# A change to a kernel

A Trainium2 kernel in raw Bass for eight cores. Each change is traced through the code before it is run; then its result is given, and at the end why.

## The inputs

The reference program's inputs, by name, type and shape, before any split over the cores:

~~~text
x: float32 [2, 512, 512]
ctx_2048: float32 [2, 1024, 512]
pos_BxS2: int32 [2, 1024]
itok_BxS_4096_4607: int32 [2, 512]
L0_xattn_Wq: float32 [2048, 512]
L0_xattn_Wk: float32 [512, 512]
L0_xattn_Wv: float32 [512, 512]
L0_xattn_Wo: float32 [512, 2048]
L0_xattn_q_norm_w: float32 [128]
L0_xattn_k_norm_w: float32 [128]
L0_ffn_gate_w: float32 [8, 512]
L0_ffn_w1: float32 [8, 352, 512]
L0_ffn_w2: float32 [8, 512, 352]
L0_ffn_w3: float32 [8, 352, 512]
L0_ffn_sw1: float32 [352, 512]
L0_ffn_sw2: float32 [512, 352]
L0_ffn_sw3: float32 [352, 512]
L0_ffn_expert_bias: float32 [8]
~~~

## The kernel

This version passes the check below. Parts that the changes do not touch are left out, as marked.

~~~python
from contextlib import ExitStack
import numpy as np
from concourse import mybir
F32, F32R, BF16, I32 = mybir.dt.float32, mybir.dt.float32r, mybir.dt.bfloat16, mybir.dt.int32
ACT, ALU, AX = mybir.ActivationFunctionType, mybir.AluOpType, mybir.AxisListType
CORES = 8
P = 128
B, S, D = 2, 512, 512
CTX = 1024
H, KVH, HD = 16, 4, 128
REP = H // KVH
DC = D // P
XB, CB = S // P, CTX // P
KT = XB + CB
KEYS = CTX + S
CHUNK = 512
KC = KEYS // CHUNK
PER_CHUNK = CHUNK // P
SCALE = 1.0 / float(np.sqrt(np.float32(HD)))
RMS_EPS, LN_EPS = 1e-6, 1e-5
HALF = HD // 2
E, TOP_K, F = 8, 2, 352
NF = -(-F // P)
FP = NF * P
W_EXP = 2 * DC * FP + NF * D
OWN = 3
X_TILES = (OWN, KT - 3, KT - 2, KT - 1)
C_TILES = tuple(i for i in range(KT) if i not in X_TILES)
LAST = KT - 1
SLOT = {i: (2 if i in (OWN, LAST) else i % 2 if i < OWN else (i - 1) % 2) for i in range(KT)}
BEFORE = {i: max((j for j in range(i) if SLOT[j] == SLOT[i]), default=None) for i in range(KT)}
PROJ = [
    ("k", 0), ("k", 1), ("v", 0), ("v", 1), ("k", 2), ("k", 3), ("v", 2), ("v", 3), ("q", 0), ("v", 4), ("k", 4),
    ("k", 5), ("v", 5), ("k", 6), ("k", 7), ("v", 6), ("q", 1), ("k", 8), ("v", 7), ("q", 2), ("v", 8), ("k", 9),
    ("q", 3), ("k", 10), ("k", 11), ("v", 9), ("v", 10), ("v", 11),
]
UNIT = {}
for _p in PROJ:
    if _p[0] != "v":
        UNIT[_p] = len(UNIT)
NU = len(UNIT)
FIRST_MAXIMA = [((0, 4), (h, h + 1)) for h in range(REP)] + [((4, 8), (h, h + 1)) for h in range(REP)] + [
    (tiles, heads) for tiles in ((8, 10), (10, KT)) for heads in ((0, 2), (2, 4))]
NMAX = KC * REP
assert len(FIRST_MAXIMA) == NMAX
X_FREE = 8
MAXIMA_IN = (2, 2, 1, 2, 0, 1, 2, 2)
MAXIMA = {kt: tuple(range(sum(MAXIMA_IN[:kt]), sum(MAXIMA_IN[:kt + 1]))) for kt in range(KT)}
STEPS = KVH * KT
RING = 3
ANGLE_PARTS = (slice(0, 2), slice(2, 6), slice(6, KT))
WARM_UP = 9
KEEP_WARM = 11
KEEP_WARM_COPY = 2
SW_PIECES = 2 * DC + NF
SW_AT = {(1, 9): 0, (1, 10): 1, (1, 11): 8, (2, 9): 2, (2, 10): 3, (2, 11): 4,
         (3, 1): 5, (3, 2): 6, (3, 3): 7, (3, 5): 9, (3, 7): 10}
SW_ORDER = [SW_AT[at] for at in sorted(SW_AT)]
SW_AFTER = {n: -(-(n + 1) * FP // (2 * REP * P)) if n < 2 * DC else 0 for n in range(SW_PIECES)}
assert sorted(SW_ORDER) == list(range(SW_PIECES))
assert all(g >= SW_AFTER[n] for (g, kt), n in SW_AT.items())
OUT_AT = 3
VEC_SHIFT = ((6, 7, 11), (5, 7, 11), (5, 7, 11), (3, 5, 7, 9))
VEC_STEPS = tuple(g * KT + kt for g in range(KVH) for kt in VEC_SHIFT[g])
MAX_SPREAD = 10
assert min(VEC_SHIFT[0]) >= 5 and all(min(v) >= 2 for v in VEC_SHIFT)
HALVES = tuple(slice(j * D // 2, (j + 1) * D // 2) for j in range(2))
LAST_OUT = tuple((h, slice(0, D), h) for h in range(REP - 1)) + ((REP - 1, HALVES[0], 6), (REP - 1, HALVES[1], 3))
def two_pi_parts():
    left, parts = 2 * np.pi, []
    for _ in range(3):
        e = np.floor(np.log2(left)) - 7
        part = np.floor(left / 2.0 ** e) * 2.0 ** e
        parts.append(float(part))
        left -= part
    return parts + [float(np.float32(left))]
ANGLE_STEPS = 4 + len(two_pi_parts())
def max_part(g, k):
    if g == 0:
        return FIRST_MAXIMA[k]
    c, h = divmod(k, REP)
    return (c * PER_CHUNK, (c + 1) * PER_CHUNK), (h, h + 1)
def max_bank(j):
    return 1 if j < X_FREE else j % 2
def used_count(s):
    g, kt = divmod(s, KT)
    return (KT - 1) * g + max(kt, 1)
def build(nc, x, ctxt, pos, wk, wv, wq, wo, normw, inv_freq, ident, wexp, sw13, sw2, gate, expert_bias, before, out):
    with ExitStack() as top:
        def sem(name):
            return top.enter_context(nc.semaphore(name))
        def sb(name, shape, dt=F32):
            return top.enter_context(nc.sbuf_tensor(name, shape, dt))
        def overlaid(name, shape):
            with nc.sbuf_tensor(name + "_plain", shape, F32) as plain:
                pass
            with nc.sbuf_tensor(name + "_16", shape[:-1] + [2 * shape[-1]], BF16) as short:
                pass
            return plain, sb(name, shape, F32R), short
        KV_G = 4 * KEYS
        kv_plain, kv, kv_16 = overlaid("kv", [P, KVH, KV_G])
# ... lines 102 to 110 left out
        earlier = sb("earlier", [P, E, E])
# ... lines 112 to 133 left out
        WORK = 22912
        work_plain, work, work_16 = overlaid("work", [P, WORK])
        def part(at, n, dt=F32):
            if dt == BF16:
                return work_16[:, 2 * at:2 * (at + n)]
            return (work if dt == F32R else work_plain)[:, at:at + n]
        W = DC * 512
# ... lines 141 to 149 left out
        A_EXPERT_END = at
# ... lines 151 to 179 left out
        acc = part(at, 2 * 512).rearrange("p (j k) -> p j k", j=2)
# ... lines 181 to 189 left out
        W_OUT = REP * D
# ... lines 191 to 194 left out
        EXPERT_AFTER = [-1, -1] + [(2 * W_OUT + (e + 1) * W_EXP // 2 - 1) // KV_G for e in range(E - 2)]
# ... lines 196 to 224 left out
        banks = top.enter_context(nc.psum_tensor("banks", [P, 8, 512], F32))
        ps_p, ps_t, ps_x = [banks[:, j] for j in (0, 1, 4, 5)], [banks[:, j] for j in (2, 3)], banks[:, 6]
        ps_s, ps_acc, ps_o, ps_gr, ps_m = [banks[:, j] for j in range(RING)], banks[:, 3], banks[:, 4], banks[:, 5], \
# ... lines 228 to 248 left out
        wv_low = [sem(f"wv_low{j}") for j in range(2)]
        wq_low = [sem(f"wq_low{j}") for j in range(2)]
        stat_done, mv_done, vare_done, rstd_done = sem("stat_done"), sem("mv_done"), sem("vare_done"), sem("rstd_done")
        xn_done, x_turned = sem("xn_done"), sem("x_turned")
        unit_mm, v_mm = sem("unit_mm"), sem("v_mm")
        kn_copied, squared, rms_eps, rms_done = sem("kn_copied"), sem("squared"), sem("rms_eps"), sem("rms_done")
        direct_done, rot_done = sem("direct_done"), sem("rot_done")
        unit_turned, k_high, k_low, v_high, v_low = (
            sem("unit_turned"), sem("k_high"), sem("k_low"), sem("v_high"), sem("v_low"))
        max_mm, max_done, max_joined, diagm_done = sem("max_mm"), sem("max_done"), sem("max_joined"), sem("diagm_done")
        s_mm, p_done, ph_done, pl_done, pv_mm = sem("s_mm"), sem("p_done"), sem("ph_done"), sem("pl_done"), sem("pv_mm")
        acc_done, sums_mm, inv_done = sem("acc_done"), sem("sums_mm"), sem("inv_done")
        part_sums = sem("part_sums")
        max_spread, max_copied, lowered = sem("max_spread"), sem("max_copied"), sem("lowered")
        sw_high_done, sw_low_done = sem("sw_high_done"), sem("sw_low_done")
        xt_high_done, xt_low_done = sem("xt_high_done"), sem("xt_low_done")
        hs_turned, hs_high_done, hs_low_done = sem("hs_turned"), sem("hs_high_done"), sem("hs_low_done")
        o_copied, out_mm = sem("o_copied"), sem("out_mm")
        x_added, xt_turned, xt_copied, gated, scored = (
            sem("x_added"), sem("xt_turned"), sem("xt_copied"), sem("gated"), sem("scored"))
        scores_scaled, hs_padded = sem("scores_scaled"), sem("hs_padded")
        picking, weighed, wb_mm = sem("picking"), sem("weighed"), sem("wb_mm")
        weight_split, diag_high_done, diag_low_done = sem("weight_split"), sem("diag_high_done"), sem("diag_low_done")
        diag_low_rest = sem("diag_low_rest")
        xe_done, up_mm, silu_done, h_done, down_mm, y_added = (
            sem("xe_done"), sem("up_mm"), sem("silu_done"), sem("h_done"), sem("down_mm"), sem("y_added"))
        def per_head(ap):
            return ap.rearrange("p (h d) -> p h d", d=HD)
        def tile_of(kind, i):
            if kind == "k":
                cols = slice(i * P, (i + 1) * P)
                return kh[:, :, cols], kl[:, :, cols]
            return per_head(q[:, i, 0]), per_head(q[:, i, 1])
        def diagonal(eng, dst, values, n):
            return eng.tensor_tensor(
                dst, idt[:, :].rearrange("p (h k) -> p h k", h=1).broadcast_to([P, n, P]),
                values.rearrange("p (h k) -> p h k", k=1).broadcast_to([P, n, P]), ALU.mult)
        def sw_piece(n):
            if n < 2 * DC:
                return tuple(w[:, n // DC, n % DC] for w in (sws, sw_high, sw_low))
            n -= 2 * DC
            return sw2s[:, n], sw2_high[n], sw2_low[:, n]
        def sums_of(ps):
            return ps.rearrange("p (h k) -> p h k", k=P)[:, :, 0:1].rearrange("p h a -> p (h a)")
        def bank(kind, i):
            return ps_p[PROJ.index((kind, i)) % len(ps_p)]
        def table(kind, i):
            return tabs[:, 2 if kind == "q" else i % 2]
        def tables_made(kind, i):
            return OWN + 2 if kind == "q" else i + 1 + (i > OWN)
        with nc.Block() as block:
            @block.sync
            def _(sp):
                def load_c(j):
                    if j >= 2:
                        sp.wait_ge(st_low, C_TILES[j - 2] + 1)
                    sp.dma_start(craw[:, j % 2], ctxt[j]).then_inc(c_loaded[j % 2], 16)
                def load_wq(g):
                    if g < 2:
                        for done, pieces in ((w_low, DC),) if g == 0 else ((wv_low[0], DC // 2), (wv_low[1], DC // 2)):
                            sp.wait_ge(done, pieces)
                    else:
                        for done in wq_low:
                            sp.wait_ge(done, DC // 2 * (g - 1))
                    sp.dma_start(wraw[g % 2], wq[g]).then_inc(wq_loaded[g % 2], 16)
# ... lines 314 to 343 left out
                for g in range(2):
                    sp.dma_start(wos[:, g], wo[g]).then_inc(wo_loaded[g], 16)
                sp.wait_ge(unit_turned, NU)
                sp.wait_ge(squared, REP * NU)
                sp.wait_ge(x_turned, XB)
                sp.dma_start(sws[:, :, :, :], sw13).then_inc(sw_loaded, 16)
# ... lines 350 to 353 left out
                for j, cols in enumerate(HALVES):
                    sp.wait_ge(y_added, j + 2)
                    sp.dma_start(out[:, cols], xres[:, cols]).then_inc(stored, 16)
                sp.wait_ge(stored, 16 * len(HALVES))
            @block.tensor
            def _(pe):
                def project(kind, i, first=0, last=DC):
                    n = PROJ.index((kind, i))
                    tile = OWN if kind == "q" else i
# ... lines 363 to 400 left out
                def turn(kind, i):
# ... lines 402 to 404 left out
                    if u >= 2:
                        pe.wait_ge(k_low, u - 1)
                    pe.wait_ge(direct_done, u + 1)
                    pe.wait_ge(rot_done, u + 1)
# ... lines 409 to 415 left out
                def turn_x(m):
                    if m == 0:
                        pe.wait_ge(idt_loaded, 16)
                    pe.wait_ge(xn_done, m + 1)
                    if m:
                        pe.wait_ge(st_low, X_TILES[m - 1] + 1)
                    for c in range(DC):
                        cols = slice(c * P, (c + 1) * P)
                        mm = pe.transpose(ps_x[:, cols], xring[:, m % 2, cols], idt[:, :])
                    mm.then_inc(x_turned, 1)
                def maxima(g, k):
                    j = NMAX * g + k
                    (first, last), heads = max_part(g, k)
                    pe.wait_ge(k_high, max(UNIT["k", last - 1], UNIT["q", g]) + 1)
                    if j == X_FREE:
                        pe.wait_ge(st_low, KT)
                    elif j:
                        pe.wait_ge(max_done, j if j < X_FREE else j - 1)
                    n = (last - first) * P
                    for h in range(*heads):
                        at = (h - heads[0]) * n
                        mm = pe.matmul(ps_m[max_bank(j)][:, at:at + n], q[:, g, 0, h * P:(h + 1) * P],
                                       kh[:, g, first * P:last * P], start=True, stop=True)
                    mm.then_inc(max_mm, 1)
                def scores(s):
                    g, kt = divmod(s, KT)
                    if s == 0:
                        pe.wait_ge(kn_copied, REP * NU)
                        pe.wait_ge(k_low, UNIT["q", 0] + 1)
                    elif s == 1:
                        pe.wait_ge(v_low, KT - 2)
                    elif s == 2:
                        pe.wait_ge(k_low, NU - 1)
                    else:
                        pe.wait_ge(k_low, NU)
                        pe.wait_ge(ph_done, s - RING + 1)
                    keys = slice(kt * P, (kt + 1) * P)
                    pe.matmul(ps_s[s % RING], kh[:, g, keys], q[:, g, 0], start=True, stop=False)
                    pe.matmul(ps_s[s % RING], kl[:, g, keys], q[:, g, 0], start=False, stop=False)
                    mm = pe.matmul(ps_s[s % RING], kh[:, g, keys], q[:, g, 1], start=False, stop=s in VEC_STEPS)
                    if s in VEC_STEPS:
                        mm.then_inc(s_mm, 1)
                def shift(s):
                    g = s // KT
                    if s in VEC_STEPS:
                        return
                    pe.wait_ge(diagm_done, g + 1)
                    pe.matmul(ps_s[s % RING], minus[:, :], diagm[:, g % 2], start=False, stop=True).then_inc(s_mm, 1)
                def spread_maxima(g):
                    pe.wait_ge(diagm_done, g + 1)
                    if g == 0:
                        pe.wait_ge(v_low, KT)
                    elif g == 1:
                        pe.wait_ge(max_copied, 1)
                    else:
                        pe.wait_ge(x_added, REP * (g - 1))
                    pe.matmul(ps_gr, minus[:, :], diagm[:, g % 2], start=True, stop=True).then_inc(max_spread, 1)
                def values(s):
                    g, kt = divmod(s, KT)
                    keys = slice(kt * P, (kt + 1) * P)
                    if kt == 0:
                        if g:
                            pe.wait_ge(o_copied, g)
                        else:
                            pe.wait_ge(v_low, KT - 1)
                    elif s == KT - 1:
                        pe.wait_ge(v_low, KT)
                    pe.wait_ge(ph_done, s + 1)
                    pe.matmul(ps_o, vh[:, g, keys], ph[:, s % RING], start=(kt == 0), stop=False)
                    pe.matmul(ps_o, vl[:, g, keys], ph[:, s % RING], start=False, stop=False)
                    pe.wait_ge(pl_done, s + 1)
                    pe.matmul(ps_o, vh[:, g, keys], pl[:, s % RING], start=False, stop=(kt == KT - 1)).then_inc(pv_mm, 1)
                def sums(g):
                    pe.wait_ge(acc_done, (KT - 1) * (g + 1) - (g == KVH - 1))
                    if g < KVH - 1:
                        pe.wait_ge(max_copied, g + 2)
                    if 0 < g < KVH - 1:
                        pe.wait_ge(x_added, REP * g)
                    for h in range(REP):
                        cols = slice(h * P, (h + 1) * P)
                        mm = pe.matmul(ps_sums[g][:, cols], acc[:, g % 2, cols], ones[:, :], start=True, stop=True)
                    mm.then_inc(sums_mm, 1)
                def last_sums():
                    pe.wait_ge(p_done, STEPS)
                    for h in range(REP):
                        cols = slice(h * P, (h + 1) * P)
                        mm = pe.matmul(ps_m[1][:, cols], p[:, (STEPS - 1) % RING, cols], ones[:, :],
                                       start=True, stop=True)
                    mm.then_inc(sums_mm, 1)
                def project_out(g, h):
                    pe.wait_ge(wo_loaded[g % 2], 16 * (g // 2 + 1))
                    pe.wait_ge(o_copied, g + 1)
                    pe.wait_ge(inv_done, g + 1)
                    if g or h:
                        pe.wait_ge(x_added, REP * g + h)
                    pe.matmul(ps_gr, oraw[:, h * P:(h + 1) * P], wos[:, g % 2, h], start=True, stop=True)\
                        .then_inc(out_mm, 1)
                def project_out_last():
                    g = KVH - 1
                    pe.wait_ge(wo_loaded[g % 2], 16 * (g // 2 + 1))
                    for h, cols, ps in LAST_OUT:
                        pe.wait_ge(o_copied, g + h + 1)
                        if cols == HALVES[-1]:
                            pe.wait_ge(inv_done, KVH)
                        pe.matmul(banks[:, ps, 0:cols.stop - cols.start], oraw[:, h * P:(h + 1) * P],
                                  wos[:, g % 2, h, cols], start=True, stop=True).then_inc(out_mm, 1)
                def idle(ps, count):
                    for _ in range(count):
                        pe.matmul(ps, minus[:, :], minus[:, :].rearrange("p (a k) -> p a k", a=1)
                                  .broadcast_to([P, 4, P]), start=True, stop=True)
# ... lines 526 to 528 left out
                for step, *what in (
# ... lines 530 to 533 left out
                    (turn, "q", 0), (project, "v", 6), (project, "q", 1), (project, "k", 8), (turn, "k", 4),
                    (turn, "k", 5), (maxima, 0, 0), (project, "v", 7), (maxima, 0, 1), (project, "q", 2),
                    (turn, "k", 6), (turn_x, 2), (maxima, 0, 2), (project, "v", 8), (maxima, 0, 3), (turn, "k", 7),
                    (project, "k", 9), (maxima, 0, 4), (turn_x, 3), (turn, "q", 1), (turn, "k", 8),
                    (project, "q", 3), (maxima, 0, 5), (project, "k", 10), (turn, "q", 2), (project, "k", 11),
                    (turn, "k", 9), (maxima, 0, 6), (project, "v", 9), (turn, "q", 3), (maxima, 0, 7),
                    (project, "v", 10), (turn, "k", 10), (maxima, 0, 8), (maxima, 0, 9), (turn, "k", 11),
                    (project, "v", 11, 0, 2), (maxima, 0, 10), (project, "v", 11, 2, 4), (maxima, 0, 11),
                ):
                    step(*what)
                for s in range(RING):
                    scores(s)
                for s in range(RING):
                    shift(s)
                for k in MAXIMA[0]:
                    maxima(1, k)
                for s in range(STEPS):
                    g, kt = divmod(s, KT)
                    if RING <= s + 2 < STEPS:
                        scores(s + 2)
                        shift(s + 2)
                    if g + 1 < KVH and s:
                        for k in MAXIMA[kt]:
                            maxima(g + 1, k)
                    values(s)
                    if s == 1:
                        spread_maxima(0)
                    elif kt == MAX_SPREAD and g + 1 < KVH:
                        spread_maxima(g + 1)
                    if s == STEPS - 3:
                        sums(g)
                    if g:
                        if kt == 1:
                            sums(g - 1)
                        elif OUT_AT <= kt < OUT_AT + REP:
                            project_out(g - 1, kt - OUT_AT)
                last_sums()
                project_out_last()
                idle(ps_o, KEEP_WARM)
                for j in range(len(HALVES)):
                    pe.wait_ge(xn_done, XB + j + 1)
                    for c in range(j * DC // 2, (j + 1) * DC // 2):
# ... lines 576 to 580 left out
                for c in range(DC):
                    pe.wait_ge(xt_copied, c * len(HALVES) // DC + 1)
                    mm = pe.matmul(ps_gate[:, 0:E], xt[:, c], gatew[:, c], start=(c == 0), stop=(c == DC - 1))
                mm.then_inc(gated, 1)
                def up(r, weights, moving):
                    if r >= 2:
                        pe.wait_ge(h_done, r - 1)
                    for k in range(2):
                        ps = (ps_1, ps_3)[k][r % 2]
                        for f in range(NF):
                            cols = slice(f * P, (f + 1) * P)
                            for c in range(DC):
                                mm = pe.matmul(ps[:, cols], weights[:, k, c, cols], moving[:, c],
                                               start=(c == 0), stop=(c == DC - 1))
                    mm.then_inc(up_mm, 1)
                def shared_up(k, chunks):
                    pe.wait_ge(sw_low_done, SW_PIECES)
                    ps = (ps_1, ps_3)[k][0][:, 0:F]
                    for c in chunks:
                        pe.wait_ge(xt_low_done, c * len(HALVES) // DC + 1)
                        pe.matmul(ps, xt_split[:, 0, c], sw_high[:, k, c, 0:F], start=(c == 0), stop=False)
                        pe.matmul(ps, xt_split[:, 0, c], sw_low[:, k, c, 0:F], start=False, stop=False)
                        mm = pe.matmul(ps, xt_split[:, 1, c], sw_high[:, k, c, 0:F], start=False, stop=(c == DC - 1))
                    if (k, c) == (1, DC - 1):
                        mm.then_inc(up_mm, 1)
                def turn_hidden():
                    pe.wait_ge(h_done, 1)
                    pe.wait_ge(hs_padded, 1)
                    for f in range(NF):
                        cols = slice(f * P, (f + 1) * P)
                        mm = pe.transpose(ps_h[:, cols], hs[:, cols], idt[:, :])
                    mm.then_inc(hs_turned, 1)
                def shared_down():
                    pe.wait_ge(hs_low_done, 1)
                    for half, ps in zip(HALVES, ps_last):
                        for f in range(NF):
                            cols = slice(f * P, (f + 1) * P)
                            pe.matmul(ps[:, 0:D // 2], hs_split[:, 0, cols], sw2_high[f][:, half], start=(f == 0), stop=False)
                            pe.matmul(ps[:, 0:D // 2], hs_split[:, 0, cols], sw2_low[:, f, half], start=False, stop=False)
                            pe.matmul(ps[:, 0:D // 2], hs_split[:, 1, cols], sw2_high[f][:, half], start=False, stop=False)
                def down(r, hidden, weights):
                    pe.wait_ge(h_done, r + 1)
                    last = r == E
                    for cols, ps in zip(HALVES, ps_last) if last else ((slice(0, D), ps_y),):
                        for f in range(NF):
                            mm = pe.matmul(ps[:, 0:cols.stop - cols.start], hidden[:, f * P:(f + 1) * P],
                                           weights[:, f, cols], start=(f == 0 and r == 1),
                                           stop=(f == NF - 1 and r >= E - 1))
                        mm.then_inc(down_mm, 1)
                def expert_up(e):
                    pe.wait_ge(expert_loaded[e], 16)
                    pe.wait_ge(xe_done, e + 1)
                    up(1 + e, experts[e][:, 0:2 * DC * FP].rearrange("p (k c f) -> p k c f", k=2, c=DC), xe[:, e % 2])
                def expert_down(e):
                    down(1 + e, hb[:, e % 2],
                         experts[e][:, 2 * DC * FP:W_EXP].rearrange("p (f d) -> p f d", f=NF))
# ... lines 637 to 659 left out
            def _(act):
                def copy(dst, src):
                    return act.activation(dst, src, ACT.Copy)
                def high(i):
                    if i == LAST:
                        act.wait_ge(unit_mm, UNIT["q", KVH - 1] + 1)
# ... lines 666 to 668 left out
                    if i in X_TILES:
                        act.wait_ge(x_turned, X_TILES.index(i) + 1)
                        src = ps_x.rearrange("p (c k) -> p c k", c=DC)
                    else:
# ... lines 673 to 676 left out
                def key_weights_high(c):
                    act.wait_ge(wk_loaded[c], 16)
                    copy(wkv[:, 0, 0, c], wraw[0][:, c]).then_inc(w_high, 1)
                def value_weights_high(c):
                    act.wait_ge(wv_loaded[c], 16)
                    copy(wkv[:, 1, 0, c], wraw[1][:, c]).then_inc(w_high, 1)
                def query_weights_high(g, c):
                    act.wait_ge(wq_loaded[g % 2], 16 * (g // 2 + 1))
                    if g:
                        act.wait_ge(unit_mm, UNIT["q", g - 1] + 1)
                    copy(wqs[:, 0, c], wraw[g % 2][:, c]).then_inc(w_high, 1)
                def sines(k):
                    tiles = ANGLE_PARTS[k]
                    act.wait_ge(ang_step, ANGLE_STEPS * (k + 1))
                    act.activation(turns[:, tiles], ang[:, tiles], ACT.Sin, scale=0.5).then_inc(half_ready, 1)
                    act.activation(sin[:, tiles], ang[:, tiles], ACT.Sin).then_inc(sin_ready, 1)
                def squares(kind, i):
                    u = UNIT[kind, i]
                    act.wait_ge(unit_mm, u + 1)
                    if u >= 2:
                        act.wait_ge(rms_done, u - 1)
                    if u:
                        act.wait_ge(squared, REP * u)
                    for h in range(REP):
                        cols = slice(h * HD, (h + 1) * HD)
                        act.activation(sq[:, cols], bank(kind, i)[:, cols], ACT.Square, scale=float(HD) ** -0.5,
                                       accum_out=ss[:, u % 2, h:h + 1]).then_inc(squared, 1)
                def normed(kind, i):
                    u = UNIT[kind, i]
                    act.wait_ge(rms_done, u + 1)
                    if u >= 2:
                        act.wait_ge(rot_done, u - 1)
                        act.wait_ge(direct_done, u - 1)
                    for h in range(REP):
                        cols = slice(h * HD, (h + 1) * HD)
                        act.activation(kn[:, u % 2, cols], bank(kind, i)[:, cols], ACT.Copy,
                                       scale=rr[:, u % 2, h:h + 1]).then_inc(kn_copied, 1)
                def value_high(i):
                    act.wait_ge(v_mm, i + 1)
                    if i == CB:
                        for done in wq_low:
                            act.wait_ge(done, DC // 2 * (KVH - 1))
                    copy(vh[:, :, i * P:(i + 1) * P], per_head(bank("v", i))).then_inc(v_high, 1)
                def turned_high(kind, i):
                    u = UNIT[kind, i]
                    act.wait_ge(unit_turned, u + 1)
                    if (kind, i) == ("q", 1):
                        act.wait_ge(cos_ready, len(ANGLE_PARTS))
                        act.wait_ge(sin_ready, len(ANGLE_PARTS))
                    if (kind, i) == ("q", KVH - 1):
                        act.wait_ge(st_low, C_TILES[-1] + 1)
                    copy(tile_of(kind, i)[0], per_head(ps_t[u % 2])).then_inc(k_high, 1)
# ... lines 729 to 757 left out
                act.wait_ge(made, 3)
                act.activation(warm[:, :], ones[:, 0:1], ACT.Exp)
                for s in range(STEPS):
                    g, kt = divmod(s, KT)
                    if s in VEC_STEPS:
                        act.wait_ge(lowered, VEC_STEPS.index(s) + 1)
                    else:
                        act.wait_ge(s_mm, s + 1)
                    if s >= RING:
                        act.wait_ge(pl_done, s - RING + 1)
                        act.wait_ge(acc_done, used_count(s - RING))
                    act.activation(p[:, s % RING], ps_s[s % RING], ACT.Exp, scale=SCALE).then_inc(p_done, 1)
                    if s >= RING:
                        act.wait_ge(pv_mm, s - RING + 1)
                    act.activation(ph[:, s % RING], ps_s[s % RING], ACT.Exp, scale=SCALE).then_inc(ph_done, 1)
                    if (g, kt) in SW_AT:
                        n = SW_AT[g, kt]
                        if SW_AFTER[n]:
                            act.wait_ge(s_mm, KT * SW_AFTER[n])
                        act.wait_ge(sw_loaded, 32)
                        copy(sw_piece(n)[1], sw_piece(n)[0]).then_inc(sw_high_done, 1)
                    if s == 2 or (kt == KT - 1 and g + 1 < KVH):
                        spread = 0 if s == 2 else g + 1
                        act.wait_ge(max_spread, spread + 1)
                        if spread == 1:
                            act.wait_ge(s_mm, KT)
                        copy(lowered_by[spread], ps_gr).then_inc(max_copied, 1)
                    if (g and kt == 0) or s == STEPS - 1:
                        done = g if kt == 0 else KVH
                        act.wait_ge(pv_mm, KT * done)
# ... lines 788 to 800 left out
                act.wait_ge(rstd_done, XB + 1)
                act.activation(score[:, :], ps_gate[:, 0:E], ACT.Sigmoid, scale=rstd[:, XB:XB + 1]).then_inc(scored, 1)
                act.activation(warm[:, :], ones[:, 0:1], ACT.Silu)
                act.wait_ge(weight_split, 2)
                for e in range(E // 2):
                    act.activation(diag_low[:, e], idt[:, :], ACT.Copy, scale=weight_low[:, e:e + 1]).then_inc(diag_low_done, 1)
                for r in range(1 + E):
                    act.wait_ge(up_mm, r + 1)
# ... lines 809 to 819 left out
            def _(pool):
                def rsqrt(m):
                    pool.wait_ge(mv_done, m + 1)
                    pool.tensor_scalar(vare[:, m:m + 1], mv[:, m, 1:2], LN_EPS, None, ALU.add).then_inc(vare_done, 1)
                    pool.wait_ge(vare_done, m + 1)
                    pool.tensor_tensor(rstd[:, m:m + 1], vare[:, m:m + 1], mhalf[:, 0:1], ALU.pow).then_inc(rstd_done, 1)
                def tables(i, j, k):
                    for a, src in ((0, cos), (1, sin)):
                        last = pool.tensor_tensor(
                            tabs[:, j, a].rearrange("p (a d) -> p a d", a=2),
                            src[:, i:i + 1, :].broadcast_to([P, 2, HALF]),
                            nw[:, k, a].rearrange("p (a d) -> p a d", a=2), ALU.mult)
                    last.then_inc(tabs_done, 1)
                def key_tables(i):
                    if i >= 2:
                        pool.wait_ge(rot_done, UNIT["k", i - 2] + 1)
                        pool.wait_ge(direct_done, UNIT["k", i - 2] + 1)
                    for k, tiles in enumerate(ANGLE_PARTS):
                        if i == tiles.start:
                            pool.wait_ge(sin_ready, k + 1)
                            pool.wait_ge(cos_ready, k + 1)
                    tables(i, i % 2, 0)
                def query_tables():
                    tables(OWN, 2, 1)
                def rms(kind, i):
                    u = UNIT[kind, i]
                    pool.wait_ge(squared, REP * (u + 1))
                    if u >= 2:
                        pool.wait_ge(kn_copied, REP * (u - 1))
                    pool.tensor_scalar(sse[:, u % 2], ss[:, u % 2], RMS_EPS, None, ALU.add).then_inc(rms_eps, 1)
                    pool.wait_ge(rms_eps, u + 1)
                    pool.tensor_tensor(rr[:, u % 2], sse[:, u % 2], mhalf[:, :], ALU.pow).then_inc(rms_done, 1)
                def direct(kind, i):
                    u = UNIT[kind, i]
                    pool.wait_ge(kn_copied, REP * (u + 1))
                    if u >= 2:
                        pool.wait_ge(unit_turned, u - 1)
                    pool.wait_ge(tabs_done, tables_made(kind, i))
                    pool.tensor_tensor(per_head(kc[:, u % 2]), per_head(kn[:, u % 2]),
                                       table(kind, i)[:, 0:1, :].broadcast_to([P, REP, HD]), ALU.mult)\
                        .then_inc(direct_done, 1)
                def value_weights_low(c):
                    pool.wait_ge(w_high, DC + c + 1)
                    pool.tensor_tensor(wkv[:, 1, 1, c], wraw[1][:, c], wkv[:, 1, 0, c].bitcast(F32), ALU.subtract)\
                        .then_inc(wv_low[1], 1)
                def query_weights_low(g, c):
                    pool.wait_ge(w_high, DC * (2 + g) + c + 1)
                    pool.tensor_tensor(wqs[:, 1, c], wraw[g % 2][:, c], wqs[:, 0, c].bitcast(F32), ALU.subtract)\
                        .then_inc(wq_low[1], 1)
                def load_expert(e):
                    pool.dma_start(experts[e], wexp[e]).then_inc(expert_loaded[e], 16)
# ... lines 871 to 894 left out
                pool.wait_ge(v_mm, KT)
                pool.wait_ge(rot_done, NU)
                pool.wait_ge(direct_done, NU)
                pool.wait_ge(squared, REP * NU)
                for e in range(E):
                    if EXPERT_AFTER[e] < 0:
                        load_expert(e)
                for s in range(STEPS):
                    g, kt = divmod(s, KT)
                    pool.wait_ge(ph_done, s + 1)
                    if s >= RING:
                        pool.wait_ge(pv_mm, s - RING + 1)
                    pool.tensor_tensor(pl[:, s % RING], p[:, s % RING], ph[:, s % RING].bitcast(F32), ALU.subtract)\
                        .then_inc(pl_done, 1)
                    if g and kt == 1:
                        pool.wait_ge(pv_mm, KT * g)
                        for e in range(E):
                            if EXPERT_AFTER[e] == g - 1:
                                load_expert(e)
                rsqrt(XB)
                pool.wait_ge(scored, 1)
                pool.wait_ge(rstd_done, XB + 1)
                pool.tensor_scalar(scaled[:, :], score[:, :], rstd[:, XB:XB + 1], None, ALU.mult).then_inc(scores_scaled, 1)
                pool.wait_ge(pv_mm, STEPS)
                pool.memset(hs[:, F:FP], 0.0).then_inc(hs_padded, 1)
                pool.wait_ge(weight_split, 2)
                diagonal(pool, diag_low[:, E // 2:E], weight_low[:, E // 2:E], E // 2).then_inc(diag_low_rest, 1)
            @block.vector
            def _(dve):
                def angles(k, first, last):
                    tiles = ANGLE_PARTS[k]
                    shape = [P, tiles.stop - tiles.start, HALF]
# ... lines 927 to 950 left out
                def cosines(k):
                    tiles = ANGLE_PARTS[k]
                    dve.wait_ge(half_ready, k + 1)
                    dve.tensor_tensor(cos[:, tiles], turns[:, tiles], turns[:, tiles], ALU.mult).then_inc(sin_squared, 1)
                    dve.wait_ge(sin_squared, k + 1)
                    dve.tensor_scalar(cos[:, tiles], cos[:, tiles], -2.0, 1.0, ALU.mult, ALU.add).then_inc(cos_ready, 1)
                def low(i):
                    dve.wait_ge(st_high, i + 1)
                    if i in X_TILES:
                        src = ps_x.rearrange("p (c k) -> p c k", c=DC)
                    else:
                        src = craw[:, C_TILES.index(i) % 2]
                    dve.tensor_tensor(st[:, SLOT[i], 1], src, st[:, SLOT[i], 0].bitcast(F32), ALU.subtract)\
                        .then_inc(st_low, 1)
                def key_weights_low(c):
                    dve.wait_ge(w_high, c + 1)
                    dve.tensor_tensor(wkv[:, 0, 1, c], wraw[0][:, c], wkv[:, 0, 0, c].bitcast(F32), ALU.subtract)\
                        .then_inc(w_low, 1)
                def value_weights_low(c):
                    dve.wait_ge(w_high, DC + c + 1)
                    dve.tensor_tensor(wkv[:, 1, 1, c], wraw[1][:, c], wkv[:, 1, 0, c].bitcast(F32), ALU.subtract)\
                        .then_inc(wv_low[0], 1)
                def query_weights_low(g, c):
                    dve.wait_ge(w_high, DC * (2 + g) + c + 1)
                    dve.tensor_tensor(wqs[:, 1, c], wraw[g % 2][:, c], wqs[:, 0, c].bitcast(F32), ALU.subtract)\
                        .then_inc(wq_low[0], 1)
                def statistics(m):
                    src = xring[:, m % 2] if m else xres[:, :]
                    dve.wait_ge(x_loaded[m], 16)
                    dve.bn_stats(stats[:, m, :], src).then_inc(stat_done, 1)
                    dve.wait_ge(stat_done, m + 1)
                    dve.bn_aggr(mv[:, m, :], stats[:, m, :]).then_inc(mv_done, 1)
                def normalise_x(m):
                    src = xring[:, m % 2] if m else xres[:, :]
                    dst = xring[:, m % 2]
                    dve.wait_ge(rstd_done, m + 1)
                    dve.wait_ge(mv_done, m + 1)
                    dve.tensor_scalar(dst, src, mv[:, m, 0:1], rstd[:, m:m + 1], ALU.subtract, ALU.mult)\
                        .then_inc(xn_done, 1)
                def rotate(kind, i):
                    u = UNIT[kind, i]
                    dve.wait_ge(kn_copied, REP * (u + 1))
                    dve.wait_ge(tabs_done, tables_made(kind, i))
                    if u >= 2:
                        dve.wait_ge(unit_turned, u - 1)
                    halves = per_head(kn[:, u % 2]).rearrange("p h (a d) -> p h a d", a=2)
                    dve.tensor_tensor(per_head(ks[:, u % 2]).rearrange("p h (a d) -> p h a d", a=2), halves[:, :, ::-1, :],
                                      table(kind, i)[:, 1:2].rearrange("p h (a d) -> p h a d", a=2)
                                      .broadcast_to([P, REP, 2, HALF]), ALU.mult).then_inc(rot_done, 1)
                def value_low(i):
                    dve.wait_ge(v_high, i + 1)
                    if i == CB:
                        for done in wq_low:
                            dve.wait_ge(done, DC // 2 * KVH)
                    cols = slice(i * P, (i + 1) * P)
                    dve.tensor_tensor(vl[:, :, cols], per_head(bank("v", i)), vh[:, :, cols].bitcast(F32), ALU.subtract)\
                        .then_inc(v_low, 1)
                def turned_low(kind, i):
                    u = UNIT[kind, i]
                    dve.wait_ge(k_high, u + 1)
                    upper, lower = tile_of(kind, i)
                    dve.tensor_tensor(lower, per_head(ps_t[u % 2]), upper.bitcast(F32), ALU.subtract).then_inc(k_low, 1)
                def maxima(g, k):
                    j = NMAX * g + k
                    (first, last), heads = max_part(g, k)
                    c = (first + 2) // PER_CHUNK if g == 0 and first == 10 else first // PER_CHUNK
                    n, count = (last - first) * P, heads[1] - heads[0]
                    dve.wait_ge(max_mm, j + 1)
                    dve.tensor_reduce(mx[:, g % 2, heads[0]:heads[1], c:c + 1].rearrange("p h a -> p (h a)"),
                                      ps_m[max_bank(j)][:, 0:count * n].rearrange("p (h k) -> p h k", h=count),
                                      AX.X, ALU.max).then_inc(max_done, 1)
                def shifts(g):
                    dve.wait_ge(max_done, NMAX * (g + 1))
                    dve.tensor_reduce(mtop[:, g % 2], mx[:, g % 2, :, 0:KC + (g == 0)], AX.X, ALU.max)\
                        .then_inc(max_joined, 1)
                    dve.wait_ge(max_joined, g + 1)
                    if g >= 2:
                        dve.wait_ge(s_mm, KT * (g - 1))
                    else:
                        dve.wait_ge(unit_mm, NU)
                    diagonal(dve, diagm[:, g % 2].rearrange("p (h k) -> p h k", h=REP), mtop[:, g % 2], REP)\
                        .then_inc(diagm_done, 1)
                for step, *what in (
# ... lines 1034 to 1053 left out
                    (turned_low, "k", 7), (query_weights_low, 3, 2), (maxima, 0, 4),
                    (rotate, "q", 2), (value_low, 8), (turned_low, "q", 1), (turned_low, "k", 8), (maxima, 0, 5),
                    (rotate, "k", 9), (low, 11), (rotate, "q", 3),
                    (turned_low, "q", 2), (maxima, 0, 6), (rotate, "k", 10), (turned_low, "k", 9),
                    (value_low, 9), (maxima, 0, 7), (rotate, "k", 11), (turned_low, "q", 3),
                    (value_low, 10), (maxima, 0, 8), (turned_low, "k", 10), (maxima, 0, 9),
                    (maxima, 0, 10), (maxima, 0, 11), (shifts, 0), (turned_low, "k", 11), (value_low, 11),
                ):
                    step(*what)
                def add_head(g, h):
                    dve.wait_ge(out_mm, REP * g + h + 1)
                    dve.wait_ge(inv_done, g + 1)
                    if g or h:
                        dve.wait_ge(x_added, REP * g + h)
                    dve.scalar_tensor_tensor(out=xres[:, :], in0=ps_gr, scalar=inv[:, g % 2, h:h + 1], in1=xres[:, :],
                                             op0=ALU.mult, op1=ALU.add).then_inc(x_added, 1)
                for s in range(STEPS):
                    g, kt = divmod(s, KT)
                    if 1 <= kt and s < STEPS - 1:
                        dve.wait_ge(p_done, s + 1)
                        if s == 1:
                            dve.wait_ge(k_low, NU)
                        else:
                            dve.wait_ge(acc_done, (KT - 1) * g + kt - 1)
                        last = kt == KT - 1 or s == STEPS - 2
                        if last and g >= 2:
                            dve.wait_ge(sums_mm, g - 1)
                        dve.tensor_tensor(acc[:, g % 2] if last else ps_acc, p[:, (s - 1) % RING] if kt == 1 else ps_acc,
                                          p[:, s % RING], ALU.add).then_inc(acc_done, 1)
                    if g and OUT_AT < kt <= OUT_AT + REP:
                        add_head(g - 1, kt - OUT_AT - 1)
                    if s + 2 in VEC_STEPS:
                        dve.wait_ge(s_mm, s + 3)
                        dve.wait_ge(max_copied, (s + 2) // KT + 1)
                        dve.tensor_tensor(ps_s[(s + 2) % RING], ps_s[(s + 2) % RING], lowered_by[(s + 2) // KT], ALU.add)\
                            .then_inc(lowered, 1)
                    if g + 1 < KVH:
                        for k in MAXIMA[kt]:
                            maxima(g + 1, k)
                        if kt == 8:
                            shifts(g + 1)
                    if (g, kt) in SW_AT:
                        n = SW_AT[g, kt]
                        plain, high, low = sw_piece(n)
                        dve.wait_ge(sw_high_done, SW_ORDER.index(n) + 1)
                        dve.tensor_tensor(low, plain, high.bitcast(F32), ALU.subtract).then_inc(sw_low_done, 1)
                    if s == STEPS - 1:
                        dve.wait_ge(sums_mm, KVH)
                        dve.tensor_copy(inv[:, g % 2], sums_of(ps_sums[g])).then_inc(part_sums, 1)
                        dve.wait_ge(part_sums, 1)
                        dve.wait_ge(sums_mm, KVH + 1)
                        dve.tensor_tensor(inv[:, g % 2], inv[:, g % 2], sums_of(ps_m[1]), ALU.add).then_inc(part_sums, 1)
                        dve.wait_ge(part_sums, 2)
                        dve.reciprocal(inv[:, g % 2], inv[:, g % 2]).then_inc(inv_done, 1)
                    if g and kt == 2:
                        dve.wait_ge(sums_mm, g)
                        dve.reciprocal(inv[:, (g - 1) % 2], sums_of(ps_gr)).then_inc(inv_done, 1)
                dve.wait_ge(inv_done, KVH)
# ... lines 1112 to 1117 left out
                for j, cols in enumerate(HALVES):
                    dve.wait_ge(x_added, REP * KVH + j)
                    dve.bn_stats(stats[:, XB + j, :], xres[:, cols]).then_inc(stat_done, 1)
                dve.wait_ge(stat_done, XB + len(HALVES))
                dve.bn_aggr(mv[:, XB, :], stats[:, XB:XB + len(HALVES), :].rearrange("p a k -> p (a k)"))\
                    .then_inc(mv_done, 1)
                for cols in HALVES:
                    dve.wait_ge(mv_done, XB + 1)
                    dve.tensor_scalar(xc[:, cols], xres[:, cols], mv[:, XB, 0:1], None, ALU.subtract).then_inc(xn_done, 1)
                for j in range(len(HALVES)):
                    chunks = slice(j * DC // 2, (j + 1) * DC // 2)
                    dve.wait_ge(xt_high_done, j + 1)
                    dve.tensor_tensor(xt_split[:, 1, chunks], xt[:, chunks], xt_split[:, 0, chunks].bitcast(F32),
                                      ALU.subtract).then_inc(xt_low_done, 1)
                def rows(ap):
                    return ap.rearrange("p (a e) -> p a e", a=1).broadcast_to([P, E, E])
                def cols(ap):
                    return ap.rearrange("p (e a) -> p e a", a=1).broadcast_to([P, E, E])
# ... lines 1136 to 1159 left out
                def expert_input(e):
                    dve.wait_ge(wb_mm, e // 4 + 1)
                    if e >= 2:
                        dve.wait_ge(up_mm, e)
                    dve.tensor_tensor(xe[:, e % 2], xt, ps_wb[e // 4][:, (e % 4) * P:(e % 4 + 1) * P]
                                      .rearrange("p (a k) -> p a k", a=1).broadcast_to([P, DC, P]), ALU.mult)\
                        .then_inc(xe_done, 1)
                def hidden(r, dst):
                    dve.wait_ge(silu_done, r + 1)
                    if r >= 3:
                        dve.wait_ge(down_mm, r - 2)
                    dve.tensor_tensor(dst, sil[:, r % 2], ps_3[r % 2][:, 0:FP], ALU.mult).then_inc(h_done, 1)
# ... lines 1172 to 1191 left out
def kernel(**inputs):
# ... lines 1193 to 1195 left out
    def across(row):
        return np.broadcast_to(row, (P,) + row.shape)
    def chunked(w):
        return w.reshape(-1, DC, P).transpose(2, 1, 0)
    def up_weight(w):
        rows = np.zeros(w.shape[:-2] + (FP, D), w.dtype)
        rows[..., :F, :] = w
        return np.moveaxis(rows.reshape(w.shape[:-2] + (FP, DC, P)), (-1, -2, -3), (-3, -2, -1))
    def down_weight(w):
        rows = np.zeros(w.shape[:-2] + (FP, D), w.dtype)
        rows[..., :F, :] = np.swapaxes(w, -1, -2)
        return np.swapaxes(rows.reshape(w.shape[:-2] + (NF, P, D)), -2, -3)
# ... lines 1208 to 1225 left out
    for core in range(CORES):
# ... lines 1227 to 1240 left out
    args = [nc.dram_tensor(f"in_{n}", maps[0][n].shape, mybir.dt.from_np(maps[0][n].dtype), kind="ExternalInput").ap()
            for n in names]
    args.append(nc.dram_tensor("out_0", (P, D), F32, kind="ExternalOutput").ap())
# ... lines 1244 to 1248 left out
~~~

## The check

Each version is built for the chip and then run in the instruction-level simulator with its race detector on. The run must end, and the outputs must be finite and agree with the reference within bounds. A version can fail by a data race, a semaphore race, a deadlock, NaN or inf, wrong values, a read of memory that it has not written, or a refusal by the build. The simulator fills memory that was never written with NaN and refuses most reads of bytes that still belong to an earlier tile. The race detector takes semaphore waits and drains, with what follows from them, as order. Queue order serves between TensorE's matmuls and transposes, except in the row-tile case below; on another engine it does not order a compute instruction's write after an earlier compute instruction's read, whatever the distance. It also counts as data races, when nothing orders them, two engines on one PSUM bank and 32-partition quadrant, reads included; two matmuls from different row tiles of one tiling mode into one bank and quadrant; and two Pool instructions in which different Q7 cores both read or both write the same 16 partitions, the cores being counted from each operand's start partition. A wait on an engine's compute instruction covers its earlier compute instructions. Most reads of SBUF or PSUM bytes last written under another tensor's name are refused, padding included.

## Change 1, to the kernel above

~~~diff
--- before.py
+++ after.py
@@ -44,9 +44,12 @@
 NMAX = KC * REP
 assert len(FIRST_MAXIMA) == NMAX
 X_FREE = 8
-MAXIMA_IN = (2, 2, 1, 2, 0, 1, 2, 2)
-MAXIMA = {kt: tuple(range(sum(MAXIMA_IN[:kt]), sum(MAXIMA_IN[:kt + 1]))) for kt in range(KT)}
 STEPS = KVH * KT
+MAXIMA_IN = (2, 2, 1, 2, 0, 1, 2, 2, 0, 0, 0, 0) * (KVH - 1)
+SHIFT_AT = (8, 20, 32)
+LATER_MAXIMA = [(g, k) for g in range(1, KVH) for k in range(NMAX)]
+MAXIMA = {s: LATER_MAXIMA[sum(MAXIMA_IN[:s]):sum(MAXIMA_IN[:s + 1])] for s in range(len(MAXIMA_IN))}
+assert sum(MAXIMA_IN) == len(LATER_MAXIMA)
 RING = 3
 ANGLE_PARTS = (slice(0, 2), slice(2, 6), slice(6, KT))
 WARM_UP = 9
@@ -84,7 +87,7 @@
     return 1 if j < X_FREE else j % 2
 def used_count(s):
     g, kt = divmod(s, KT)
-    return (KT - 1) * g + max(kt, 1)
+    return (KT - 1) * g + kt
 def build(nc, x, ctxt, pos, wk, wv, wq, wo, normw, inv_freq, ident, wexp, sw13, sw2, gate, expert_bias, before, out):
     with ExitStack() as top:
         def sem(name):
@@ -258,7 +261,7 @@
         max_mm, max_done, max_joined, diagm_done = sem("max_mm"), sem("max_done"), sem("max_joined"), sem("diagm_done")
         s_mm, p_done, ph_done, pl_done, pv_mm = sem("s_mm"), sem("p_done"), sem("ph_done"), sem("pl_done"), sem("pv_mm")
         acc_done, sums_mm, inv_done = sem("acc_done"), sem("sums_mm"), sem("inv_done")
-        part_sums = sem("part_sums")
+        part_sums, acc_begun = sem("part_sums"), sem("acc_begun")
         max_spread, max_copied, lowered = sem("max_spread"), sem("max_copied"), sem("lowered")
         sw_high_done, sw_low_done = sem("sw_high_done"), sem("sw_low_done")
         xt_high_done, xt_low_done = sem("xt_high_done"), sem("xt_low_done")
@@ -545,16 +548,15 @@
                     scores(s)
                 for s in range(RING):
                     shift(s)
-                for k in MAXIMA[0]:
-                    maxima(1, k)
+                for of in MAXIMA[0]:
+                    maxima(*of)
                 for s in range(STEPS):
                     g, kt = divmod(s, KT)
                     if RING <= s + 2 < STEPS:
                         scores(s + 2)
                         shift(s + 2)
-                    if g + 1 < KVH and s:
-                        for k in MAXIMA[kt]:
-                            maxima(g + 1, k)
+                    for of in MAXIMA.get(s, ()) if s else ():
+                        maxima(*of)
                     values(s)
                     if s == 1:
                         spread_maxima(0)
@@ -770,6 +772,11 @@
                     if s >= RING:
                         act.wait_ge(pv_mm, s - RING + 1)
                     act.activation(ph[:, s % RING], ps_s[s % RING], ACT.Exp, scale=SCALE).then_inc(ph_done, 1)
+                    if kt == 0:
+                        act.wait_ge(acc_done, (KT - 1) * g)
+                        if g == 0:
+                            act.wait_ge(k_low, NU)
+                        act.activation(ps_acc, ps_s[s % RING], ACT.Exp, scale=SCALE).then_inc(acc_begun, 1)
                     if (g, kt) in SW_AT:
                         n = SW_AT[g, kt]
                         if SW_AFTER[n]:
@@ -906,6 +913,11 @@
                         pool.wait_ge(pv_mm, s - RING + 1)
                     pool.tensor_tensor(pl[:, s % RING], p[:, s % RING], ph[:, s % RING].bitcast(F32), ALU.subtract)\
                         .then_inc(pl_done, 1)
+                    if (g, kt) in SW_AT:
+                        n = SW_AT[g, kt]
+                        plain, high, low = sw_piece(n)
+                        pool.wait_ge(sw_high_done, SW_ORDER.index(n) + 1)
+                        pool.tensor_tensor(low, plain, high.bitcast(F32), ALU.subtract).then_inc(sw_low_done, 1)
                     if g and kt == 1:
                         pool.wait_ge(pv_mm, KT * g)
                         for e in range(E):
@@ -1071,14 +1083,14 @@
                     g, kt = divmod(s, KT)
                     if 1 <= kt and s < STEPS - 1:
                         dve.wait_ge(p_done, s + 1)
-                        if s == 1:
-                            dve.wait_ge(k_low, NU)
+                        if kt == 1:
+                            dve.wait_ge(acc_begun, g + 1)
                         else:
                             dve.wait_ge(acc_done, (KT - 1) * g + kt - 1)
                         last = kt == KT - 1 or s == STEPS - 2
                         if last and g >= 2:
                             dve.wait_ge(sums_mm, g - 1)
-                        dve.tensor_tensor(acc[:, g % 2] if last else ps_acc, p[:, (s - 1) % RING] if kt == 1 else ps_acc,
+                        dve.tensor_tensor(acc[:, g % 2] if last else ps_acc, ps_acc,
                                           p[:, s % RING], ALU.add).then_inc(acc_done, 1)
                     if g and OUT_AT < kt <= OUT_AT + REP:
                         add_head(g - 1, kt - OUT_AT - 1)
@@ -1087,16 +1099,10 @@
                         dve.wait_ge(max_copied, (s + 2) // KT + 1)
                         dve.tensor_tensor(ps_s[(s + 2) % RING], ps_s[(s + 2) % RING], lowered_by[(s + 2) // KT], ALU.add)\
                             .then_inc(lowered, 1)
-                    if g + 1 < KVH:
-                        for k in MAXIMA[kt]:
-                            maxima(g + 1, k)
-                        if kt == 8:
-                            shifts(g + 1)
-                    if (g, kt) in SW_AT:
-                        n = SW_AT[g, kt]
-                        plain, high, low = sw_piece(n)
-                        dve.wait_ge(sw_high_done, SW_ORDER.index(n) + 1)
-                        dve.tensor_tensor(low, plain, high.bitcast(F32), ALU.subtract).then_inc(sw_low_done, 1)
+                    for of in MAXIMA.get(s, ()):
+                        maxima(*of)
+                    if s in SHIFT_AT:
+                        shifts(SHIFT_AT.index(s) + 1)
                     if s == STEPS - 1:
                         dve.wait_ge(sums_mm, KVH)
                         dve.tensor_copy(inv[:, g % 2], sums_of(ps_sums[g])).then_inc(part_sums, 1)
~~~

### Trace

1. The hunks, in order.
 - Constants: `MAXIMA_IN` becomes 36 entries, `MAXIMA` is keyed by the step `s` and holds `(g, k)` pairs, and `SHIFT_AT` is new.
 - `used_count`: `max(kt, 1)` becomes `kt`. It sets the ACT wait on `acc_done` before a `p` slot is rewritten.
 - A new semaphore `acc_begun`.
 - PE: the maxima loops use the new table.
 - ACT: at `kt == 0` there is a third Exp, from `ps_s[s % RING]` into `ps_acc` (bank 3), with waits on `acc_done` and `k_low`.
 - Pool: the `sw_low` subtractions are added after `pl`.
 - DVE: the first add of a group waits on `acc_begun` and reads `ps_acc` instead of the previous `p` slot.
 - DVE: maxima and shifts use the new table, and the `sw_low` block is gone.

2. Maxima table. Twelve entries sum to 2+2+1+2+0+1+2+2 = 12, so 36 entries sum to 36, which equals `len(LATER_MAXIMA)` = 3·12. At s = 0 the slice is 0:2, giving (1,0) and (1,1). At s = 12 it is 12:14, giving (2,0) and (2,1). At s = 35 it is empty. PE emits `MAXIMA[0]` before the loop and skips it at s = 0 through `if s else ()`. For s ≥ 36, `get` returns the empty tuple. `SHIFT_AT` 8, 20, 32 is `kt == 8` of groups 0 to 2, giving shifts 1, 2, 3. `STEPS` now stands above its users. The order equals the earlier one.

3. Slot reuse of `p`. Does `used_count` still cover every reader? At s = 3 ACT waits `acc_done >= used_count(0)` = 0. Slot 0 held step 0, which DVE no longer reads, because the add at s = 1 reads `ps_acc` and `p[:, 1]`. The other reader is Pool's `pl`, covered by `pl_done >= 1`. At s = 4, `used_count(1)` = 1 is the add of step 1. At s = 15, `used_count(12)` = 11. At s = 47, `used_count(44)` = 33 + 8 = 41, the add of step 44. A wait for 0 passes at once. The counts match.

4. Bank 3 at the start. `ps_acc` is `banks[:, 3]`, which also serves as `ps_t[1]`. At g = 0 ACT waits `k_low >= NU`. Each `turned_low` follows `k_high`, which follows `unit_turned`, so the PE transposes, ACT reads and DVE reads of `ps_t` are finished. Can that wait deadlock? Step 0 already needs `s_mm >= 1`, whose `shift(0)` needs `diagm_done >= 1`. On DVE, `(shifts, 0)` is followed directly by `(turned_low, "k", 11)`, which needs `k_high` from ACT. Part of ACT's preparatory list is left out. `turned_high` is defined for that list, and nothing printed in the step loop issues it, so the count has to be made before step 0. No printed line closes a cycle.

5. Bank 3 across groups. At s = 12 ACT waits `acc_done >= 11`. The eleventh add is s = 11, and it reads `ps_acc` into `acc`. It needs `p_done >= 12`, already given by ACT at step 11. DVE then waits `acc_begun >= 2` at s = 13. For g = 3, `acc_done >= 33` is the add at s = 35, and `acc_begun >= 4` follows. Between those, ACT is alone on bank 3. The DVE add has one PSUM input and one SBUF input, and the skill allows one PSUM tensor input. ACT reads fp32 PSUM and writes fp32 PSUM, which is legal. The accumulator side holds.

6. The source bank of the third Exp. It reads `ps_s[s % RING]` with s = 12g, so bank 0. The next writer of bank 0 is `scores(12g + 3)`, whose wait is `pe.wait_ge(ph_done, s - RING + 1)`, that is `ph_done >= 12g + 1`. That count is raised by the second Exp, `act.activation(ph[:, s % RING], ...).then_inc(ph_done, 1)`. The third Exp comes after it and raises only `acc_begun`, for which PE has no printed wait. Is the read ordered before the PE write by something else?

7. Groups 1 to 3. `scores(15)` is issued in iteration 13, after `values(12)` of iteration 12. `values(12)` has `pe.wait_ge(o_copied, g)` with g = 1. The ACT block that begins `if (g and kt == 0) or s == STEPS - 1` stands after the third Exp in the same step. Its copy is in lines left out, but if it raises `o_copied` there, the wait covers the earlier ACT instruction. The same would hold for `scores(27)` and `scores(39)`.

8. Group 0. `scores(3)` is issued in iteration 1, where `RING <= s + 2` first holds. PE waits up to that point:
 - before the loop: `scores(0..2)` wait for `kn_copied`, `k_low`, `v_low`; the shifts for `diagm_done >= 1`; `maxima(1, 0)` and `maxima(1, 1)` for `k_high`, which ACT raises before step 0, and for `max_done` 11 and 12;
 - iteration 0: `values(0)` takes the `else` branch, `v_low >= 11`, then `ph_done >= 1` and `pl_done >= 1`;
 - iteration 1: `scores(3)` waits `k_low >= NU` and `ph_done >= 1`.
 
 `o_copied` is not waited on, since `if g:` is false. `pl_done` 1 comes from Pool, which waited for `ph_done >= 1`, the second Exp. `k_low` comes from DVE and is a condition of the third Exp, not a consequence. `spread_maxima(0)` follows `scores(3)`, and its ACT counterpart `max_copied` is made at ACT step 2.

9. Does DVE carry the order indirectly? DVE waits `acc_begun >= 1` at s = 1. Only DVE increments after that wait would carry it, the first being `acc_done` 1. `k_low`, `v_low` and `max_done` up to 12 are all made before that loop, so none carries it. The third Exp of step 0 reads bank 0 on all four quadrants while nothing orders `pe.matmul(ps_s[0], kh[:, 0, keys], q[:, 0, 0], start=True, ...)` of `scores(3)` after it. This is a read against a write of the same bytes, and also a PE and ACT pair on one bank and quadrant, which the Trainium skill's PSUM page names as a collision. Pool's subtraction may give the Exp time to finish, but time is not order to the detector.

10. `sw_low` on Pool. At s = 21, `SW_AT[(1, 9)]` = 0. ACT copies the high half at step 21 and Pool waits `sw_high_done >= 1`. `SW_ORDER.index` gives 0 to 10 as ACT's step order does. Of Pool's counts ACT at step s waits directly only for `pl_done` s - 2, made by Pool before its step-s wait, so no cycle shows. `sw_low_done` has a single raiser and still reaches 11. All three operands are SBUF tensors with the subtraction form that Pool already runs on the weights. The placement of `sw_low` is in lines left out, so any overlay against earlier DVE readers is not judged.

11. Weighing. The table, slot counts, bank 3 and Pool move show no printed fault. Step 8 leaves a read of bank 0 by ACT at step 0 unordered with PE's write in `scores(3)`, and this follows from the waits on every schedule. It should be reported early in the attention loop, as a data race.

Verdict before the run: it fails with a data race (chance of passing: 5 in 100).

### Result

The version failed with a data race.

~~~text
PsumBankConflict: PSUM bank conflict (core 0): PE WRITE(banks) and the earlier Activation READ(banks) both use PSUM bank 0, partitions 0-31, and nothing orders them: the earlier instruction is Activation instruction #203 and engine PE is only synchronized with Activation instructions through #202.
Prior Instruction I-2334 : ACT Activation wait:S[k_low]>=16 out=[dt.float32@banks_set+1536:[[4096, 128], [1, 512]]] in=[dt.float32@banks_set:[[4096, 128], [1, 512]], 0, 0.0883883491610206, 0] func=ActivationFunctionType.Exp  update:S[acc_begun]++1
Current Instruction I-849 :  PE Matmult wait:S[ph_done]>=1 out=[dt.float32@banks_set:[[4096, 128], [1, 512]]] in=[dt.float32r@q_set:[[4096, 128], [1, 512]], dt.float32r@kv_set+384:[[24576, 128], [1, 128]]] start_tensor_calc=True stop_tensor_calc=False tile_size=(128, 128) tile_position=(0, 0) 
~~~

## Trying a fix

Step 8 found it: Activation #203 is step 0's third Exp, raising `acc_begun`; PE I-849 is `scores(3)`, whose `ph_done>=1` reaches only #202. PE must wait for `acc_begun` before reusing bank 0; the same wait serves `scores(15)`, `scores(27)` and `scores(39)`.

~~~diff
--- before.py
+++ after.py
@@ -453,4 +453,6 @@
                         pe.wait_ge(k_low, NU)
                         pe.wait_ge(ph_done, s - RING + 1)
+                        if s % KT == RING:
+                            pe.wait_ge(acc_begun, s // KT + 1)
                     keys = slice(kt * P, (kt + 1) * P)
                     pe.matmul(ps_s[s % RING], kh[:, g, keys], q[:, g, 0], start=True, stop=False)
~~~

`acc_begun` 1 to 4 come from the third Exps of steps 0, 12, 24 and 36, so `scores` of steps 3, 15, 27 and 39 now follow them. No cycle shows: each Exp needs DVE adds of the previous group only, or `k_low` 16, which `scores(3)` already requires. The remaining risk is a hidden fault in the Pool move, whose overlays are left out; the waits through `sw_high_done` and `acc_done` likely order it. Chance of passing: 88 in 100.

The patched version passed the check.

The pass confirms that the added PE wait cures the race without a deadlock; the patched version was not run on a chip. The forecast's "previous group only" is false: each third Exp also follows ACT's wait on `s_mm`, and those of steps 12, 24 and 36 follow its waits on `pl_done` and `pv_mm` too. Its Pool ordering guesses at left-out lines. Moving that Exp before the `ph` Exp is another place, untested.

## Why change 1 failed

The check's text decides: a wait on an engine's compute instruction covers its earlier compute instructions, not a later one. Before the change, the Exp raising `ph_done` was the last printed ACT reader of the slot, so PE's wait sufficed.

On a chip, the PSUM page's `PSUM_COLLISION` would mostly corrupt the read, here the softmax sums' first term. Pool's `pl_done` may usually give the Exp time; how often they overlap is not run.

The trace in hindsight. Steps 8 and 9 decided it and hold: the direct wait falls short, and the route through DVE is closed. Step 7 rested on left-out lines for `o_copied`, and step 4 on ACT's left-out list. The message names only the group 0 pair, and the patched version waits in all four groups, so whether groups 1 to 3 needed the wait stays untested. Its pass settles, for the checker, the deadlock question of step 4 and the overlay doubt of step 10.

To carry over. When a change adds a further read of a slot after the instruction whose semaphore frees that slot, check that a wait of the next writer covers the new reader, by that reader's own increment or by one ordered after it, especially in the first trips where other waits are skipped.
